# A change to a kernel

A Trainium2 kernel in raw Bass. Each change is traced through the code before it is run; then its result is given, and at the end why.

## The inputs

From the reference program:

~~~python
kernel_name = 'mk_perceiver_d2_seqx_r8_9b854c'
~~~

The reference program's inputs, by name, type and shape:

~~~text
x: float32 [128, 32, 128]
ctx_1024: float32 [128, 257, 128]
mask_1x1xSxS2_fk0: float32 [1, 1, 32, 257]
mask_BxS2_bk0: bool [128, 257]
L0_attn_w_qkv: float32 [128, 3072]
L0_attn_w_out: float32 [1024, 128]
L0_attn_b_out: float32 [128]
L0_ffn_ln1_weight: float32 [128]
L0_ffn_ln1_bias: float32 [128]
L0_ffn_ln2_weight: float32 [128]
L0_ffn_ln2_bias: float32 [128]
L0_ffn_qkv_weight: float32 [192, 128]
L0_ffn_proj_weight: float32 [128, 128]
L0_ffn_router_weight: float32 [128, 8]
L0_ffn_moe_w1: float32 [8, 128, 256]
L0_ffn_moe_w2: float32 [8, 256, 128]
L1_xattn_Wq: float32 [128, 128]
L1_xattn_Wk: float32 [128, 128]
L1_xattn_Wv: float32 [128, 128]
L1_xattn_Wo: float32 [128, 128]
L1_attn_norm_w: float32 [128]
L1_attn_Wq: float32 [128, 1024]
L1_attn_Wkv: float32 [128, 1024]
L1_attn_Wout: float32 [512, 128]
L1_attn_q_gamma: float32 [16, 64]
L1_attn_k_gamma: float32 [8, 64]
L1_ffn_w1s: float32 [128, 512]
L1_ffn_w2s: float32 [128, 512]
L1_ffn_w3s: float32 [512, 128]
L1_ffn_W1: float32 [8, 128, 512]
L1_ffn_W2: float32 [8, 128, 512]
L1_ffn_W3: float32 [8, 512, 128]
L1_ffn_Wg: float32 [128, 8]
~~~

## The kernel

This version passes the check below. Parts that the changes do not touch are left out, as marked.

~~~python
from contextlib import ExitStack
import numpy as np
import concourse.bass as bass
from concourse import mybir
ALU = mybir.AluOpType
ACT = mybir.ActivationFunctionType
F32 = mybir.dt.float32
U8 = mybir.dt.uint8
U32 = mybir.dt.uint32
AX = mybir.AxisListType.X
P = 128
B, S, D = 128, 32, 128
NT = B * S // P
# ... lines 14 to 19 left out
ST = NT + 8
NR = 20
# ... lines 22 to 33 left out
def wait(eng, sem, value):
    if isinstance(value, int) and value <= 0:
        return
    eng.wait_ge(sem, value)
# ... lines 38 to 41 left out
def ts(t, w):
    return bass.ds(t * w, w)
# ... lines 44 to 60 left out
def residual_tile(dve, k, t, add, chain, done, late=1):
# ... lines 62 to 96 left out
def stage_ctx_glu(nc, k, x, ident, ctxN, ctx_last, ahead):
    NC, LAST = 2, J - 1
    JF = NC * P
    with ExitStack() as ctx:
        def sb(name, shape, dt=F32):
            return ctx.enter_context(nc.sbuf_tensor("glu_" + name, shape, dt))
# ... lines 103 to 111 left out
        xT = [sb(f"xT{i}", [P, P]) for i in range(2)]
# ... lines 113 to 115 left out
        pX, pG, pY, pH = k.bank[0], k.bank[5], k.bank[6], k.bank[7]
        pC = k.bank[1:5]
        FIRST = WAYS
        GROUPS = ((0, FIRST), (4, 12), (12, 22), (22, 32))
# ... lines 120 to 140 left out
        added = sem("residual_chain")
# ... lines 142 to 145 left out
        def _(sp):
# ... lines 147 to 152 left out
            def load_x(g):
                lo, hi = GROUPS[g]
# ... lines 155 to 185 left out
            def transpose(t, slot):
                pe.wait_ge(normed, t + 1)
                wait(pe, xt_ready, t)
                pe.transpose(pX[:, 0:P], xn[slot % 2][:, :], k.ident[:, :]).then_inc(turned, 1)
# ... lines 190 to 282 left out
        def _(dve):
            def look(t, slot):
                dve.bn_stats(x_stats[slot][:, :], k.X[:, t, :]).then_inc(stats, 1)
# ... lines 286 to 374 left out
def spread(ap, n):
    return ap.unsqueeze(2).broadcast_to([ap.shape[0], ap.shape[1], n])
def stage_linear_attention(nc, k, w, wo, bo, ahead):
# ... lines 378 to 382 left out
    with ExitStack() as ctx:
        def sb(name, shape, dt=F32):
            return ctx.enter_context(nc.sbuf_tensor("lin_" + name, shape, dt))
# ... lines 386 to 390 left out
        xT = [sb(f"xT{i}", [P, P]) for i in range(2)]
# ... lines 392 to 428 left out
        added = sem("residual_chain")
# ... lines 430 to 440 left out
        def _(pe):
# ... lines 442 to 510 left out
            def body(t, slot, first, last):
# ... lines 512 to 514 left out
                for h in range(2):
                    before = (t, 0) if h else (t - 1, 1)
# ... lines 517 to 546 left out
        def _(act):
# ... lines 548 to 574 left out
            def body(t, slot, first, last):
                if first:
                    x_copy(t, slot)
                for h in range(2):
                    u = unit(t, h)
                    before = (t, 0) if h else (t - 1, 1)
# ... lines 581 to 683 left out
def stage_clamped_attention(nc, k, w_q, w_kv, wo, gam, nw, mask, empty, slots, ahead):
# ... lines 685 to 690 left out
    with ExitStack() as ctx:
        def sb(name, shape, dt=F32):
            return ctx.enter_context(nc.sbuf_tensor("gqa_" + name, shape, dt))
# ... lines 694 to 701 left out
        xT = [sb(f"xT{i}", [P, P]) for i in range(2)]
# ... lines 703 to 732 left out
        added = sem("residual_chain")
# ... lines 734 to 1023 left out
def stage_norm_transpose(nc, k, name, src, rows, wb=None, wr=None, hidden=False):
    with ExitStack() as ctx:
        def sb(nm, shape, dt=F32):
            return ctx.enter_context(nc.sbuf_tensor(f"{name}_{nm}", shape, dt))
        def sem(nm):
            return k.semaphore(f"{name}_{nm}")
        pT, pL = k.bank[0:3], k.bank[3]
# ... lines 1031 to 1058 left out
        def _(dve):
            for t in range(NT):
                dve.tensor_scalar(rows[:, t, 0:D], src[:, t, :], k.MV[:, t, 0:1], rstd[:, t:t + 1],
                                  ALU.subtract, ALU.mult).then_inc(normed, 1)
# ... lines 1063 to 1065 left out
def stage_batch_attention(nc, k, w_q, w_k, w_v, hdiag, cadd):
    G, QH, HD = 4, 4, 8
    W, AT0 = 32, 24
    VB = 2 * AT0 + HD
    SCALE = HD ** -0.5
    with ExitStack() as ctx:
        def sb(name, shape, dt=F32):
            return ctx.enter_context(nc.sbuf_tensor("bat_" + name, shape, dt))
# ... lines 1074 to 1082 left out
        ones = sb("ones_between_zeros", [P, VB])
# ... lines 1084 to 1087 left out
        pS, pT, pO, pF = k.bank[0:4], k.bank[4:6], k.bank[6], k.bank[7]
# ... lines 1089 to 1092 left out
        ones_set, scaled = sem("ones_set"), sem("head_diag_scaled")
        staged, f_made, kept = sem("ln_staged"), sem("qkv_made"), sem("rows_kept")
# ... lines 1095 to 1105 left out
        def _(pe):
# ... lines 1107 to 1137 left out
            def body(s, slot, first, last):
                if first:
                    warm_up(pe, k, pO, 4)
                    pe.wait_ge(ones_set, 4)
# ... lines 1142 to 1160 left out
        def _(act):
# ... lines 1162 to 1174 left out
            def t_copy(s, slot, g):
                act.wait_ge(t_made, G * s + g + 1)
                wait(act, pv_made, s - 1)
                act.activation(pt[slot][g][:, :], pT[g % 2][:, :], ACT.Copy).then_inc(t_copied, 1)
            def keep_row(t):
                act.activation(k.HID[:, t, :], k.X[:, t, :], ACT.Identity, bias=k.SHIFT[:, ts(t, 1)],
                               scale=k.RSTD[:, ts(t, 1)]).then_inc(kept, 1)
            def body(s, slot, first, last):
                if first:
                    act.wait_ge(ones_set, 4)
# ... lines 1185 to 1206 left out
        def _(pool):
# ... lines 1208 to 1210 left out
            def spread_k(s, slot):
                pool.wait_ge(qk_copied, s + 1)
                wait(pool, s_made, G * (s - 1))
                pool.tensor_tensor(kb[slot][:, :, :], qk[slot][:, 1, :].unsqueeze(1).broadcast_to([P, QH, P]),
                                   spread(hscaled[:, :], P), ALU.mult).then_inc(k_spread, 1)
            def shift(s, g):
                pool.wait_ge(s_max, QH * (G * s + g + 1))
                pool.tensor_tensor(sx[g][:, :, :], sx[g][:, :, :], spread(mx[g][:, :], P),
                                   ALU.subtract).then_inc(s_shifted, 1)
            def body(s, slot, first, last):
                if first:
                    stage(s, slot)
                    for i in range(2):
                        pool.memset(va[i][:, :, :], 0.0).then_inc(ones_set, 1)
                    pool.memset(ones[:, :], 0.0).then_inc(ones_set, 1)
                    pool.wait_ge(ones_set, 3)
                    pool.memset(ones[:, AT0:AT0 + HD], 1.0).then_inc(ones_set, 1)
# ... lines 1228 to 1240 left out
        def _(dve):
# ... lines 1242 to 1249 left out
            def o_norm(s, slot):
                dve.wait_ge(pv_made, s + 1)
                dve.reciprocal(rs[slot][:, :], pO[:, RC]).then_inc(recip, 1)
# ... lines 1253 to 1262 left out
def stage_projection(nc, k, w, wb, wr, kept):
# ... lines 1264 to 1266 left out
    with ExitStack() as ctx:
        def sb(name, shape, dt=F32):
            return ctx.enter_context(nc.sbuf_tensor("prj_" + name, shape, dt))
# ... lines 1270 to 1272 left out
        pY, pT, pL = k.bank[0:4], k.bank[4:6], k.bank[6]
# ... lines 1274 to 1313 left out
        def _(act):
# ... lines 1315 to 1317 left out
            def copy(g):
                act.wait_ge(turned, g + 1)
                act.activation(k.LT[:, span(g), :], pT[g % 2][:, :].rearrange("p (t n) -> p t n", n=P), ACT.Identity,
                               bias=wb[:, 1:2], scale=wb[:, 0:1]).then_inc(copied, 1)
# ... lines 1322 to 1327 left out
        def _(dve):
# ... lines 1329 to 1338 left out
            def norm(g):
                dve.wait_ge(rooted, g + 1)
                dve.reciprocal(k.RSTD[:, span(g)], k.SD[:, span(g)]).then_inc(rstd_ready, 1)
                dve.wait_ge(rstd_ready, g + 1)
                wait(dve, turned, g - 1)
                for i, t in enumerate(tiles(g)):
                    dve.tensor_scalar(row(g, i), k.HID[:, t, :], k.MV[:, t, 0:1], k.RSTD[:, t:t + 1],
                                      ALU.subtract, ALU.mult).then_inc(normed, 1)
# ... lines 1347 to 1354 left out
        def _(pool):
            for g in range(NG):
                pool.wait_ge(hid_added, g + 1)
                pool.tensor_tensor(k.X[:, span(g), :], k.X[:, span(g), :], k.HID[:, span(g), :], ALU.add)\
                    .then_inc(summed, 1)
                if g < KEPT:
                    pool.wait_ge(normed, W * g + W)
# ... lines 1362 to 1377 stand in the diff
    SHARE, PLACE = D, D + 1
    with ExitStack() as ctx:
        def sb(name, shape, dt=F32):
            return ctx.enter_context(nc.sbuf_tensor("moe_" + name, shape, dt))
        sems, scope = [], ExitStack()
        def sem(name):
# ... lines 1384 to 1390 stand in the diff
        acc = [sb(f"prefix{i}", [P, NT, E]) for i in range(2)]
        need, full = sb("tokens_of", [P, E]), sb("tiles_compared", [P, E, NR])
        ends = [sb(f"ends{i}", [P, E]) for i in range(2)]
        spot, picks = sb("spot", [P, NR, E]), sb("picked_spot", [P, NR, E])
        spots = [sb(f"slot_float{c}", [P, NR]) for c in range(2)]
        slots = [sb(f"slot{c}", [P, NR], U32) for c in range(2)]
# ... lines 1397 to 1407 stand in the diff
        h_made, gelued, y_made, added, stats = (sem(n) for n in ("h_made", "gelu_done", "y_made", "added", "stats"))
        numbered, slots_known, tiles_known = sem("rows_numbered"), sem("slots_known"), sem("tiles_known")
        scattered = k.semaphore("moe_rows_scattered")
        pool_waited, paired, joined = (sem(n) for n in ("pool_waited", "results_paired", "results_added"))
        fetched = [sem(f"results_landed{g}") for g in range(len(GROUPS))]
        landed = [sem(f"rows_landed{i}") for i in range(WAYS)]
        stored = [k.semaphore(f"moe_y_stored{i}") for i in range(OUTS)]
        turned, xt_ready, picked, th_made, t_gelued, ty_made, y_scaled = (sem(n) for n in (
# ... lines 1416 to 1433 left out
        def _(sp):
            clear_stale(sp, k)
            sp.wait_ge(scattered, 16 * 2 * NR)
            def again(before, t, slot, stores):
                sp.wait_ge(turned, before + 1)
                sp.wait_ge(stored[slot % OUTS], 16 * stores)
                sp.dma_start(xr[slot][:, :], rows[ts(t, P), :]).then_inc(landed[slot], 16)
            for slot in range(WAYS):
                sp.dma_start(xr[slot][:, :], rows[ts(slot, P), :]).then_inc(landed[slot], 16)
# ... lines 1443 to 1447 left out
            for g, (lo, hi) in enumerate(GROUPS):
                for c, dst in enumerate((k.HID, k.AT)):
                    of = results[c * NR * P:(c + 1) * NR * P, :].rearrange("(p t) d -> p t d", t=NR)
                    sp.dma_start(dst[:, lo:hi, :], of[:, lo:hi, :]).then_inc(fetched[g], 16)
# ... lines 1452 to 1457 stand in the diff
            for c in range(2):
                pool.wait_ge(slots_known, c + 1)
                for t in range(NR):
                    pool.indirect_dma_start(rows, bass.IndirectOffsetOnAxis(slots[c][:, t:t + 1], 0), kept[c][:, t, :],
                                            None).then_inc(scattered, 16)
            def body(t, slot):
                pool.wait_ge(y_scaled, t + 1)
                pool.sem_inc(pool_waited, 1)
                pool.indirect_dma_start(results, bass.IndirectOffsetOnAxis(xr[slot][:, PLACE:PLACE + 1].bitcast(U32), 0),
                                        yo[slot % OUTS][:, :], None).then_inc(stored[slot % OUTS], 16)
            tiles(pool, body)
            for g, (lo, hi) in enumerate(GROUPS):
                pool.wait_ge(fetched[g], 32)
# ... lines 1471 to 1495 stand in the diff
                    for e in range(E):
                        n = E * i + e
# ... lines 1498 to 1505 stand in the diff
                wait(pe, xt_ready, t - 1)
                pe.transpose(pX[slot % 2][:, 0:P], xr[slot][:, 0:D], k.ident[:, :]).then_inc(turned, 1)
            def slot_h(t, slot):
                pe.wait_ge(xt_ready, t + 1)
# ... lines 1510 to 1525 stand in the diff
                    transpose(t, slot)
                if not ends_at(t):
                    transpose(t + 1, (slot + 1) % WAYS)
                slot_h(t, slot)
# ... lines 1530 to 1533 left out
            dense(range(EARLY), True)
            pe.wait_ge(gelued, NF * E * EARLY)
            pe.wait_ge(added, TB * E * EARLY)
# ... lines 1537 to 1539 left out
            dense(range(EARLY, len(DENSE)), False)
        @block.scalar
        def _(act):
            def dense(some):
                for i in some:
                    for e in range(E):
                        n = E * i + e
                        wait(act, y_made, n - 1)
                        for c in range(NF):
                            act.wait_ge(h_made, NF * n + c + 1)
                            act.activation(ge[e % 2][:, c, :], pH[e % 2][c][:, :], ACT.Gelu_apprx_tanh).then_inc(gelued, 1)
            def x_copy(t, slot):
                act.wait_ge(turned, t + 1)
                wait(act, th_made, t - 1)
                act.activation(xT[slot % 2][:, :], pX[slot % 2][:, 0:P], ACT.Identity, bias=wb[:, 1:2],
                               scale=wb[:, 0:1]).then_inc(xt_ready, 1)
            def body(t, slot):
# ... lines 1557 to 1560 left out
                act.wait_ge(th_made, t + 1)
                wait(act, ty_made, t - 1)
                act.activation(tg[slot % 2][:, :], pT[slot % 2][:, 0:F], ACT.Gelu_apprx_tanh).then_inc(t_gelued, 1)
            act.wait_ge(shifted, 1)
            act.activation(pr[:, :, :], pr[:, :, :], ACT.Exp).then_inc(exped, 1)
            dense(range(EARLY))
            tiles(act, body)
            dense(range(EARLY, len(DENSE)))
        @block.vector
        def _(dve):
            count = [0]
            def link(ins):
# ... lines 1573 to 1609 stand in the diff
            link(dve.tensor_copy(need[:, :], ends[0][:, :]))
            d, n = 1, 0
            while d < E:
                link(dve.tensor_copy(ends[1 - n][:, 0:d], ends[n][:, 0:d]))
                link(dve.tensor_tensor(ends[1 - n][:, d:], ends[n][:, d:], ends[n][:, 0:E - d], ALU.add))
                d, n = 2 * d, 1 - n
            link(dve.tensor_tensor(need[:, :], ends[n][:, :], need[:, :], ALU.subtract))
# ... lines 1617 to 1631 stand in the diff
            dve.tensor_scalar(tile_expert[:, :], te[:, :], float(E - 1), None, ALU.min).then_inc(tiles_known, 1)
            looked = [0]
            def look(lo, hi):
                for t in range(lo, hi):
                    dve.bn_stats(k.BNS[:, t, :], k.X[:, t, :]).then_inc(stats, 1)
                looked[0] += hi - lo
                aggregate(dve, k, stats, looked[0], lo, hi)
            def take(i, e):
                n = E * i + e
                dve.wait_ge(y_made, n + 1)
                for m in range(TB):
                    t = DENSE[i] * TB + m
                    if e:
                        dve.wait_ge(added, TB * n - TB + m + 1)
                    dve.scalar_tensor_tensor(out=k.X[:, t, :], in0=pY[e % BANKS][:, m * D:(m + 1) * D],
                                             scalar=k.COMB[:, t, e:e + 1], in1=k.X[:, t, :],
# ... lines 1648 to 1655 stand in the diff
                dve.tensor_scalar(yo[slot % OUTS][:, :], pZ[slot % 2][:, 0:D], xr[slot][:, SHARE:SHARE + 1], None,
                                  ALU.mult).then_inc(y_scaled, 1)
            def body(t, slot):
                if begins(t):
                    pick(t, slot)
# ... lines 1661 to 1666 left out
            def join(g, lo, hi):
                dve.wait_ge(paired, g + 1)
                dve.tensor_tensor(k.X[:, lo:hi, :], k.X[:, lo:hi, :], k.HID[:, lo:hi, :], ALU.add).then_inc(joined, 1)
                dve.wait_ge(joined, g + 1)
                look(lo, hi)
            for i in range(EARLY):
                for e in range(E):
# ... lines 1674 to 1689 stand in the diff
    TB = 4
    NB, FIRST = NT // TB, 6
    WAYS = 6
    GROUPS = ((0, 8), (8, 16), (16, 24), (24, 28), (28, 32))
    v1, v2, v3 = shared
    with ExitStack() as ctx:
        def sb(name, shape, dt=F32):
            return ctx.enter_context(nc.sbuf_tensor(name, shape, dt))
# ... lines 1698 to 1701 left out
        ones = sb("top_ones", [P, P])
        sel, tmp = sb("top_selected", [P, NT, E]), sb("top_tmp", [P, NT, E])
        acc = [sb(f"top_prefix{i}", [P, NT, E]) for i in range(2)]
        top = sb("top_top", [P, NT])
        need, full = sb("top_tokens_of", [P, E]), sb("top_tiles_compared", [P, E, NT])
# ... lines 1707 to 1712 left out
        xT = [sb(f"slt_xT{i}", [P, P]) for i in range(2)]
        ta = [sb(f"slt_gelu{i}", [P, F]) for i in range(2)]
        tg = [sb(f"slt_gh_T{i}", [P, F]) for i in range(2)]
        we = [sb(f"slt_w{i}", [P, 2, F]) for i in range(2)]
        yo = [sb(f"slt_y{i}", [P, D]) for i in range(2)]
        pA, pB, pSY, pT = k.bank[0:2], k.bank[2:4], k.bank[4:6], k.bank[4:6]
        pR, pC, pY = k.bank[6], k.bank[7], k.bank[6:8]
        chain, ones_set, sel_ready, ranked, slots_known = (sem(n) for n in (
            "chain", "ones_set", "selected_ready", "ranks_made", "slots_known"))
        a_made, b_made, gelued, gated, sy_made, added = (sem(n) for n in (
            "a_made", "b_made", "gelu_done", "gated", "shared_y_made", "shared_added"))
        scattered, summed, kept = sem("rows_scattered"), sem("results_added"), sem("out_stored")
        numbered, pool_waited = sem("rows_numbered"), sem("pool_waited")
        gathered = [sem(f"results_landed{g}") for g in range(len(GROUPS))]
        landed = [sem(f"rows_landed{i}") for i in range(WAYS)]
        stored = [sem(f"y_stored{i}") for i in range(2)]
        turned, xt_ready, picked, h_made, t_gelued, t_gated, y_made, y_copied = (sem(n) for n in (
# ... lines 1730 to 1733 left out
        def _(sp):
            def load(t, slot):
                sp.dma_start(xr[slot][:, :], rows[ts(t, P), :]).then_inc(landed[slot], 16)
# ... lines 1737 to 1740 left out
            def again(before, t, w, stores):
                sp.wait_ge(turned, before + 1)
# ... lines 1743 to 1753 left out
            for g, (lo, hi) in enumerate(GROUPS):
                sp.dma_start(res[:, lo:hi, :], of_tokens[:, lo:hi, :]).then_inc(gathered[g], 16)
            rows_of = out.rearrange("(t b) s h -> (b s) t h", b=BT)
            for g, (lo, hi) in enumerate(GROUPS):
                sp.wait_ge(summed, g + 1)
                sp.dma_start(rows_of[:, lo:hi, :], k.X[:, lo:hi, :]).then_inc(kept, 16)
            sp.wait_ge(kept, 16 * len(GROUPS))
        @block.gpsimd
        def _(pool):
            pool.memset(ones[:, :], 1.0).then_inc(ones_set, 1)
            pool.tensor_copy(k.XN[:, :, D:D + 1].bitcast(U32), tokens[:, :].unsqueeze(2)).then_inc(numbered, 1)
            pool.wait_ge(numbered, 1)
            pool.wait_ge(slots_known, 1)
# ... lines 1767 to 1776 left out
        def _(pe):
# ... lines 1778 to 1783 left out
            def shared_y(b, c):
                pe.wait_ge(gated, b * NF + c + 1)
                if c == 0:
                    wait(pe, added, TB * (b - 1))
# ... lines 1788 to 1792 left out
            def ranks():
                pe.wait_ge(ones_set, 1)
                pe.wait_ge(sel_ready, 1)
                pe.matmul(pR[:, 0:NT * E], low[:, :], sel[:, :, :], start=True, stop=True)
                pe.matmul(pC[:, 0:NT * E], ones[:, :], sel[:, :, :], start=True, stop=True).then_inc(ranked, 1)
            def transpose(t, slot):
                pe.wait_ge(landed[slot], 16 * (t // WAYS + 1) if isinstance(t, int) else
                           16 * ((t - slot) // WAYS + 1))
                wait(pe, xt_ready, t - 1)
                pe.transpose(pT[slot % 2][:, 0:P], xr[slot][:, 0:D], k.ident[:, :]).then_inc(turned, 1)
            def h(t, slot):
                pe.wait_ge(xt_ready, t + 1)
                pe.wait_ge(picked, t + 1)
# ... lines 1806 to 1839 left out
            pe.wait_ge(added, TB * FIRST)
            pe.wait_ge(slots_known, 1)
# ... lines 1842 to 1851 left out
        def _(act):
# ... lines 1853 to 1856 left out
            def x_copy(t, slot):
                act.wait_ge(turned, t + 1)
                wait(act, h_made, 2 * (t - 1))
                act.activation(xT[slot % 2][:, :], pT[slot % 2][:, 0:P], ACT.Copy).then_inc(xt_ready, 1)
# ... lines 1861 to 1883 left out
        def _(dve):
            count = [0]
            def link(ins):
                ins.then_inc(chain, 1)
                count[0] += 1
                dve.wait_ge(chain, count[0])
# ... lines 1890 to 1895 left out
            def add(b):
                dve.wait_ge(sy_made, NF * b + NF)
                dve.tensor_tensor(k.X[:, ts(b, TB), :], k.X[:, ts(b, TB), :],
                                  pSY[b % 2][:, :].rearrange("p (i d) -> p i d", d=D), ALU.add).then_inc(added, TB)
            def sum_results(g, lo, hi):
                dve.wait_ge(gathered[g], 16)
                dve.wait_ge(added, hi)
                dve.tensor_tensor(k.X[:, lo:hi, :], k.X[:, lo:hi, :], res[:, lo:hi, :], ALU.add).then_inc(summed, 1)
            def pick(t, slot):
                e = dve.value_load(k.TE[0:1, ts(t, 1)], min_val=0, max_val=E - 1)
                wait(dve, h_made, 2 * (t - 1))
                dve.tensor_copy(we[slot % 2][:, :, :], w12[:, ts(e, 2), :]).then_inc(picked, 1)
            def body(t, slot, first, last):
                if first:
                    dve.wait_ge(slots_known, 1)
# ... lines 1911 to 1920 left out
            dve.sem_inc(sel_ready, 1)
            gate(0, 0)
            dve.wait_ge(ranked, 1)
            in_tile = pC[:, 0:NT * E].rearrange("p (t e) -> p t e", e=E)
# ... lines 1925 to 1955 left out
            dve.tensor_copy(k.SLOT[:, :], top[:, :]).then_inc(slots_known, 1)
# ... lines 1957 to 1973 left out
def stage_cross_attention(nc, k, d, preloaded, ahead):
# ... lines 1975 to 1977 left out
    with ExitStack() as ctx:
        def sb(name, shape, dt=F32):
            return ctx.enter_context(nc.sbuf_tensor("xat_" + name, shape, dt))
# ... lines 1981 to 1989 left out
        xT = [sb(f"xT{i}", [P, P]) for i in range(2)]
# ... lines 1991 to 2018 left out
        kept, ck_ready, mkept, padded, mb_ready, negated = (sem(n) for n in (
# ... lines 2020 to 2026 left out
        y_made, added = sem("y_made"), sem("residual_chain")
# ... lines 2028 to 2052 left out
        def _(pe):
# ... lines 2054 to 2112 left out
            def body(t, slot, first, last):
# ... lines 2114 to 2166 left out
                if last:
# ... lines 2168 to 2172 left out
                    pe.wait_ge(added, 2 * (t - 1) + 1)
# ... lines 2174 to 2185 left out
        def _(act):
            def x_copy(t, slot, at):
                act.wait_ge(turned, t + 1)
                wait(act, q_made, t - 1)
                act.activation(xT[slot][:, :], unit_bank(*at)[:, 0:P], ACT.Copy).then_inc(xt_ready, 1)
# ... lines 2191 to 2206 left out
            def p_copy(t, slot, j):
# ... lines 2208 to 2210 left out
                act.activation(pl[j % 2][:, :, :], spread(sx[j % 2][:, :, LAST], 32), ACT.Copy).then_inc(p_spread, 1)
# ... lines 2212 to 2241 left out
        def _(pool):
            def spread_r(t, slot, j):
# ... lines 2244 to 2246 left out
                pool.tensor_tensor(rw[j % 2][:, :, :], spread(rs[j % 2][:, :], 32),
                                   hrow[:, :].unsqueeze(1).broadcast_to([P, G, 32]), ALU.mult).then_inc(r_spread, 1)
            def read_pad(t, slot):
                pool.wait_ge(pad_landed[slot], 16 * (half(t, slot) + 1))
                pool.sem_inc(pool_waited, 1)
                pool.tensor_scalar(keep[:, :, :], pad[slot][:, :, :], -1.0, 1.0, ALU.mult, ALU.add).then_inc(kept, 1)
                pool.tensor_scalar(mp[:, :, :], pad[slot][:, :, :], PADDED, 0.0, ALU.mult, ALU.add).then_inc(padded, 1)
            def keep_mask(t, slot):
                pool.wait_ge(kept, t + 1)
# ... lines 2256 to 2277 left out
            def body(t, slot, first, last):
                if first:
                    pool.wait_ge(pad_landed[slot], 16)
                    pool.tensor_scalar(keep[:, :, :], pad[slot][:, :, :], -1.0, 1.0, ALU.mult, ALU.add).then_inc(kept, 1)
                    pool.wait_ge(kept, 1)
# ... lines 2283 to 2305 left out
        def _(dve):
            def norm(t, slot):
                wait(dve, turned, t - 1)
                dve.tensor_scalar(xn[slot][:, :], k.X[:, t, :], k.MV[:, t, 0:1], k.RSTD[:, ts(t, 1)],
                                  ALU.subtract, ALU.mult).then_inc(normed, 1)
# ... lines 2311 to 2337 left out
            def reciprocal(t, slot, j):
                u = BT * t + j
                dve.wait_ge(s_exp, G * u + G)
                wait(dve, r_spread, u - 1)
                dve.reciprocal(rs[j % 2][:, :], sm[j % 2][:, :]).then_inc(recip, 1)
# ... lines 2343 to 2365 left out
            def body(t, slot, first, last):
                if first:
# ... lines 2368 to 2372 left out
                    dve.wait_ge(kept, 1)
# ... lines 2374 to 2426 left out
def build(nc, a, out):
    with ExitStack() as ctx:
        k = Core(nc, ctx)
        def sb(name, shape, dt=F32):
            return ctx.enter_context(nc.sbuf_tensor(name, shape, dt))
        k.psum = ctx.enter_context(nc.psum_tensor("bank", [P, 8, 512], F32))
        k.bank = [k.psum[:, i, :] for i in range(8)]
# ... lines 2434 to 2443 left out
        k.COMB = sb("expert_shares", [P, NT, 8])
        gqa = [sb("gqa_w_q", [P, 2, 512]), sb("gqa_w_kv", [P, 2, 512]), sb("gqa_w_out", [P, 4, D]),
               sb("gqa_gamma", [P, 2, 6]), sb("gqa_norm_w", [P, 1]), sb("gqa_causal", [P, S])]
        low, down = sb("earlier_rows", [P, P]), sb("countdown", [P, 8])
        with ExitStack() as early:
            def eb(name, shape):
                return early.enter_context(nc.sbuf_tensor(name, shape, F32))
            lin = [eb("lin_w_qkv", [P, 3, 2, 512]), eb("lin_w_out", [P, 8, D]), eb("lin_b_out", [P, D])]
            bat = [eb("bat_w_q", [P, P]), eb("bat_w_k", [P, P]), eb("bat_w_v", [P, 32]), eb("bat_head_diag", [P, 4]),
# ... lines 2453 to 2459 stand in the diff
                ("q_table", [P, 2, 2 * P]), ("cos_k", [P, J]), ("sin_k", [P, J]), ("head_in_group", [P, 4]),
                ("mask", [P, J]), ("head_of_row", [P, 32]))]
            for_linear = [(lin[0][:, :, :, :], a["lin_wqkv"]), (lin[1][:, :, :], a["lin_wout"]),
                          (lin[2][:, :], a["lin_bout"][0].partition_broadcast(P))]
            for_batch = [(t[:, :], a[n]) for t, n in zip(
# ... lines 2465 to 2471 stand in the diff
            for_clamped = [(t[tuple(slice(None) for _ in t.shape)], a[n]) for t, n in zip(
                gqa, ("gqa_wq", "gqa_wkv", "gqa_wout", "gqa_gamma", "gqa_normw", "causal"))]
            stage_ctx_glu(nc, k, a["x"], a["ident"], a["ctxN"], a["ctx_last"], for_linear)
            deviation_phase(nc, k, "ln2")
            stage_linear_attention(nc, k, *lin, for_batch + for_experts + for_cross)
            with ExitStack() as moe:
                k.HID = moe.enter_context(nc.sbuf_tensor("hidden", [P, NT, D], F32))
                k.LT = moe.enter_context(nc.sbuf_tensor("ln_T", [P, NT, P], F32))
                k.AT = moe.enter_context(nc.sbuf_tensor("attn_T", [P, NT, P], F32))
                deviation_phase(nc, k, "ln3", twice=True)
                stage_norm_transpose(nc, k, "ln3b", k.X, k.AT, ln_b, hidden=True)
# ... lines 2483 to 2489 stand in the diff
        k.TE = sb("expert_of_tile", [P, ST], U32)
        counts, router = sb("counts", [P, ST]), sb("glx_router", [P, 8])
        tokens = sb("token_numbers", [P, NT], U32)
        w12, w3 = sb("expert_w12", [P, 16, 512]), sb("expert_w3", [P, 8 * 512])
        shared = [sb("shared_w1", [P, 512]), sb("shared_w2", [P, 512]), sb("shared_w3", [P, 4, D])]
        for_last = [(counts[:, :], a["counts"]), (tokens[:, :], a["token_numbers"]), (router[:, :], a["glx_router"]),
# ... lines 2496 to 2500 left out
        k.LT, k.XN = sb("ln6_T", [P, NT, P]), sb("rows_normed", [P, NT, D + 1])
        deviation_phase(nc, k, "ln6")
        stage_norm_transpose(nc, k, "ln6a", k.X, k.XN, wr=router)
        stage_routed_experts(nc, k, low, down, counts, shared, w12, w3, tokens, a["slot_rows"], a["token_results"], out)
# ... lines 2505 to 2509 left out
def layouts(i):
# ... lines 2511 to 2523 left out
    o["lin_bout"] = g["L0_attn_b_out"].reshape(1, D)
    o["causal"] = (row[:, None] % S <= np.arange(S)[None]).astype(np.float32)
    order = [half * 8 + 2 * (2 * (c // 2) + r) + c % 2 for half in range(2) for c in range(4) for r in range(2)]
    o["gqa_wq"] = g["L1_attn_Wq"].reshape(D, 16, 64)[:, order].reshape(D, 2, 512)
    o["gqa_wkv"] = g["L1_attn_Wkv"].reshape(D, 2, 2, 256).transpose(0, 2, 1, 3).reshape(D, 2, 512)
    o["gqa_wout"] = g["L1_attn_Wout"].reshape(4, P, D).transpose(1, 0, 2)
    qg = g["L1_attn_q_gamma"][order].reshape(2, 4, P)
    kg = g["L1_attn_k_gamma"].reshape(2, 2, P)
    o["gqa_gamma"] = np.concatenate([qg, kg], 1).transpose(2, 0, 1)
    o["gqa_normw"] = g["L1_attn_norm_w"].reshape(D, 1)
    qkv = g["L0_ffn_qkv_weight"].reshape(4, 48, D)
    o["bat_wq"] = qkv[:, 0:32].reshape(P, D).T
    o["bat_wk"] = np.tile(qkv[:, 32:40], (1, 4, 1)).reshape(P, D).T
    o["bat_wv"] = qkv[:, 40:48].reshape(32, D).T
    o["bat_wproj"] = g["L0_ffn_proj_weight"].T
    o["bat_head_diag"] = ((row[:, None] % 32) // 8 == np.arange(4)[None]).astype(np.float32)
    o["bat_causal"] = np.where(row[:, None] >= row[None], 0.0, -1e30).astype(np.float32)
    o["moe_ln1"] = np.stack([g["L0_ffn_ln1_weight"], g["L0_ffn_ln1_bias"]], 1)
    o["moe_ln2"] = np.stack([g["L0_ffn_ln2_weight"], g["L0_ffn_ln2_bias"]], 1)
# ... lines 2543 to 2550 stand in the diff
    unused = np.zeros((NS * P, D + 2), np.float32)
    unused.view(np.uint32)[:, D + 1] = 2 * NR * P + np.arange(NS * P)
    o["moe_empty"] = unused
    o["counts"] = np.tile(np.arange(ST, dtype=np.float32), (P, 1))
    o["token_numbers"] = (row[:, None] * NT + np.arange(NT)[None]).astype(np.uint32)
    empty = np.zeros((ST * P, D + 1), np.float32)
    empty.view(np.uint32)[:, D] = NT * P + np.arange(ST * P)
    o["empty_rows"] = empty
    o["glx_router"] = g["L1_ffn_Wg"]
    o["glx_w12"] = np.stack([g["L1_ffn_W1"], g["L1_ffn_W2"]], 1).transpose(2, 0, 1, 3).reshape(P, 16, 512)
    o["glx_w3"] = g["L1_ffn_W3"].reshape(8, 4, P, D).transpose(2, 0, 1, 3).reshape(P, -1)
    o["glx_shared1"], o["glx_shared2"] = g["L1_ffn_w1s"][None], g["L1_ffn_w2s"][None]
    o["glx_shared3"] = g["L1_ffn_w3s"].reshape(1, 4, P, D).transpose(0, 2, 1, 3)
    swap = np.arange(P) ^ 1
# ... lines 2565 to 2567 left out
    inv = (1.0 / 10000.0 ** (np.arange(0, 8, 2, dtype=np.float32) / 8)).astype(np.float32)
    angle = np.arange(J, dtype=np.float32)[:, None] * np.concatenate([inv, inv])[None]
# ... lines 2570 to 2590 left out
    for name, shape in (("moe_rows", (NS * P, D + 2)), ("moe_results", (2 * NR * P + NS * P, D)), ("slot_rows", (ST * P, D + 1)), ("token_results", (NT * P + ST * P, D))):
# ... lines 2592 to 2595 left out
~~~

## The check

Each version is built for the chip and then run in the instruction-level simulator with its race detector on. The run must end, and the outputs must be finite and agree with the reference within bounds. A version can fail by a data race, a semaphore race, a deadlock, NaN or inf, wrong values, a read of memory that it has not written, or a refusal by the build. The simulator fills memory that was never written with NaN and refuses most reads of bytes that still belong to an earlier tile. The race detector takes semaphore waits and drains, with what follows from them, as order. Queue order serves between TensorE's matmuls and transposes, except in the row-tile case below; on another engine it does not order a compute instruction's write after an earlier compute instruction's read, whatever the distance. It also counts as data races, when nothing orders them, two engines on one PSUM bank and 32-partition quadrant, reads included; two matmuls from different row tiles of one tiling mode into one bank and quadrant; and two Pool instructions in which different Q7 cores both read or both write the same 16 partitions, the cores being counted from each operand's start partition. A wait on an engine's compute instruction covers its earlier compute instructions. Most reads of SBUF or PSUM bytes last written under another tensor's name are refused, padding included.

## Change 1, to the kernel above

~~~diff
--- before.py
+++ after.py
@@ -1362,16 +1362,17 @@
                     pool.tensor_copy(kept[1][:, span(g), 0:D], kept[0][:, span(g), 0:D]).then_inc(doubled, 1)
 def first_of(dve, link, tmp, onehot, values, top, down):
     link(dve.tensor_tensor(tmp, values, spread(top, 8), ALU.is_equal))
-    link(dve.tensor_tensor(tmp, tmp, down.unsqueeze(1).broadcast_to([P, NT, 8]), ALU.mult))
+    link(dve.tensor_tensor(tmp, tmp, down.unsqueeze(1).broadcast_to([P, top.shape[1], 8]), ALU.mult))
     link(dve.tensor_reduce(top, tmp, AX, ALU.max))
     link(dve.tensor_tensor(onehot, tmp, spread(top, 8), ALU.is_equal))
-def stage_experts_two(nc, k, low, down, at, places, kept, wb, w1, w2, rows, results):
+def stage_experts_two(nc, k, low, down, at, places, kept, wb, wp, rows, results):
     E, F = 8, 256
     CAP = -(-(B * S * 2 * 5) // (E * 4))
     NF = F // P
     TB = 4
     DENSE = tuple(range(NR // TB, NT // TB))
     EARLY = 2
+    LATE = 4
     BANKS = 4
     WAYS, OUTS = 8, 4
     GROUPS = ((0, 8), (8, 16), (16, NR))
@@ -1384,7 +1385,7 @@
             sems.append(scope.enter_context(nc.semaphore("moe_" + name)))
             return sems[-1]
         ge = [sb(f"gelu{i}", [P, NF, TB * P]) for i in range(2)]
-        ones = sb("ones", [P, P])
+        ones, minus = sb("ones", [P, P]), sb("minus_ones", [P, P])
         top, top2, tot = sb("top", [P, NT]), sb("top2", [P, NT]), sb("total", [P, NT])
         pr, tmp, sel = (sb(n, [P, NT, E]) for n in ("probs", "tmp", "selected"))
         oh = [sb(f"onehot{c}", [P, NT, E]) for c in range(2)]
@@ -1397,11 +1398,13 @@
         past, te, tile_expert = sb("tiles_past", [P, NS, E]), sb("tile_count", [P, NS]), sb("tile_expert", [P, NS], U32)
         xr = [sb(f"slot_row{i}", [P, D + 2]) for i in range(WAYS)]
         xT = [sb(f"slot_xT{i}", [P, P]) for i in range(2)]
-        we = [sb(f"picked_w1{i}", [P, F]) for i in range(2)]
+        we = [sb(f"picked_w{i}", [P, 2 * F]) for i in range(4)]
         tg = [sb(f"slot_gelu{i}", [P, F]) for i in range(2)]
         yo = [sb(f"slot_y{i}", [P, D]) for i in range(OUTS)]
         pH, pY = (k.bank[0:2], k.bank[2:4]), k.bank[4:8]
-        pR, pC = k.bank[7][:, 0:NT * E], k.bank[7][:, NT * E:2 * NT * E]
+        PARTS = ((0, NR), (NR, NT))
+        pR = [k.bank[7][:, 2 * lo * E:(lo + hi) * E] for lo, hi in PARTS]
+        pC = [k.bank[7][:, (lo + hi) * E:2 * hi * E] for lo, hi in PARTS]
         pX, pT, pZ = k.bank[0:2], k.bank[2:4], k.bank[6:8]
         ones_set, chain, exped, sel_ready, ranked, shifted, known = (sem(n) for n in (
             "ones_set", "chain", "exp_done", "selected_ready", "ranks_made", "shifted", "shares_known"))
@@ -1452,6 +1455,7 @@
         @block.gpsimd
         def _(pool):
             pool.memset(ones[:, :], 1.0).then_inc(ones_set, 1)
+            pool.memset(minus[:, :], -1.0).then_inc(ones_set, 1)
             for c in range(2):
                 pool.tensor_copy(kept[c][:, :, PLACE:PLACE + 1].bitcast(U32), places[:, c, :].unsqueeze(2)).then_inc(numbered, 1)
             pool.wait_ge(numbered, 2)
@@ -1471,25 +1475,27 @@
                 pool.tensor_tensor(k.HID[:, lo:hi, :], k.HID[:, lo:hi, :], k.AT[:, lo:hi, :], ALU.add).then_inc(paired, 1)
         @block.tensor
         def _(pe):
-            def ranks():
-                pe.wait_ge(ones_set, 1)
-                pe.wait_ge(sel_ready, 1)
-                pe.matmul(pR, low[:, :], sel[:, :, :], start=True, stop=True)
-                pe.matmul(pC, ones[:, :], sel[:, :, :], start=True, stop=True).then_inc(ranked, 1)
+            def ranks(part):
+                lo, hi = PARTS[part]
+                pe.wait_ge(ones_set, 2)
+                pe.wait_ge(sel_ready, part + 1)
+                pe.matmul(pR[part], low[:, :], sel[:, lo:hi, :], start=True, stop=False)
+                pe.matmul(pR[part], minus[:, :], sel[:, lo:hi, :], start=False, stop=True)
+                pe.matmul(pC[part], ones[:, :], sel[:, lo:hi, :], start=True, stop=True).then_inc(ranked, 1)
             def h(n, b, e):
                 wait(pe, gelued, NF * (n - 1))
                 for c in range(NF):
-                    pe.matmul(pH[e % 2][c][:, :], w1[:, e * F + c * P:e * F + (c + 1) * P], k.LT[:, ts(b, TB), :],
+                    pe.matmul(pH[e % 2][c][:, :], wp[:, 2 * e * F + c * P:2 * e * F + (c + 1) * P], k.LT[:, ts(b, TB), :],
                               start=True, stop=True).then_inc(h_made, 1)
             def y(n, e):
                 pe.wait_ge(gelued, NF * n + NF)
                 wait(pe, added, TB * (n - BANKS + 1))
                 if n == BANKS - 1:
-                    pe.wait_ge(known, 1)
+                    pe.wait_ge(known, 2)
                 for i in range(TB):
                     for c in range(NF):
                         m = pe.matmul(pY[e % BANKS][:, i * D:(i + 1) * D], ge[e % 2][:, c, i * P:(i + 1) * P],
-                                      w2[:, (e * NF + c) * D:(e * NF + c + 1) * D], start=(c == 0), stop=(c == NF - 1))
+                                      wp[:, (2 * e + 1) * F + c * D:(2 * e + 1) * F + (c + 1) * D], start=(c == 0), stop=(c == NF - 1))
                 m.then_inc(y_made, 1)
             def dense(some, ranking):
                 for i in some:
@@ -1498,8 +1504,8 @@
                         h(n, DENSE[i], e)
                         if e or i != some[0]:
                             y(n - 1, (e - 1) % E)
-                        if ranking and i == 0 and e == 2:
-                            ranks()
+                        if ranking and i == 0 and 1 <= e < 3:
+                            ranks(e - 1)
                 y(E * some[-1] + E - 1, E - 1)
             def transpose(t, slot):
                 pe.wait_ge(landed[slot], 16 * (turns(t, slot, WAYS) + 1))
@@ -1510,16 +1516,15 @@
                 pe.wait_ge(picked, t + 1)
                 wait(pe, t_gelued, t - 1)
                 for c in range(NF):
-                    m = pe.matmul(pT[slot % 2][:, c * P:(c + 1) * P], we[slot % 2][:, c * P:(c + 1) * P], xT[slot % 2][:, :],
+                    m = pe.matmul(pT[slot % 2][:, c * P:(c + 1) * P], we[slot % 4][:, c * P:(c + 1) * P], xT[slot % 2][:, :],
                                   start=True, stop=True)
                 m.then_inc(th_made, 1)
             def slot_y(t, slot):
-                e = pe.value_load(tile_expert[0:1, ts(t, 1)], min_val=0, max_val=E - 1)
                 pe.wait_ge(t_gelued, t + 1)
                 wait(pe, y_scaled, t - 1)
                 for c in range(NF):
                     m = pe.matmul(pZ[slot % 2][:, 0:D], tg[slot % 2][:, c * P:(c + 1) * P],
-                                  w2[:, bass.ds(e * F + c * D, D)], start=(c == 0), stop=(c == NF - 1))
+                                  we[slot % 4][:, F + c * D:F + (c + 1) * D], start=(c == 0), stop=(c == NF - 1))
                 m.then_inc(ty_made, 1)
             def body(t, slot):
                 if begins(t):
@@ -1573,37 +1578,57 @@
                 ins.then_inc(chain, 1)
                 count[0] += 1
                 dve.wait_ge(chain, count[0])
+            def choose(lo, hi):
+                p, o0, o1, c = pr[:, lo:hi, :], oh[0][:, lo:hi, :], oh[1][:, lo:hi, :], k.COMB[:, lo:hi, :]
+                a, b, sums, t = top[:, lo:hi], top2[:, lo:hi], tot[:, lo:hi], tmp[:, lo:hi, :]
+                link(dve.tensor_reduce(sums, p, AX, ALU.add))
+                link(dve.reciprocal(sums, sums))
+                link(dve.tensor_tensor(p, p, spread(sums, E), ALU.mult))
+                link(dve.tensor_reduce(a, p, AX, ALU.max))
+                link(dve.tensor_copy(sums, a))
+                first_of(dve, link, t, o0, p, a, down[:, :])
+                link(dve.scalar_tensor_tensor(out=c, in0=o0, scalar=-2.0, in1=p, op0=ALU.mult, op1=ALU.add))
+                link(dve.tensor_reduce(b, c, AX, ALU.max))
+                link(dve.tensor_tensor(sums, sums, b, ALU.add))
+                first_of(dve, link, t, o1, c, b, down[:, :])
+                dve.tensor_tensor(sel[:, lo:hi, :], o0, o1, ALU.add).then_inc(sel_ready, 1)
+            def share(part, lo, hi):
+                dve.wait_ge(sel_ready, part + 1)
+                link(dve.reciprocal(tot[:, lo:hi], tot[:, lo:hi]))
+                link(dve.tensor_tensor(pr[:, lo:hi, :], pr[:, lo:hi, :], spread(tot[:, lo:hi], E), ALU.mult))
+                link(dve.tensor_tensor(pr[:, lo:hi, :], pr[:, lo:hi, :], sel[:, lo:hi, :], ALU.mult))
+            def rank(part, lo, hi, before):
+                n = hi - lo
+                dve.wait_ge(ranked, part + 1)
+                link(dve.tensor_copy(acc[0][:, lo:hi, :], pC[part].rearrange("p (t e) -> p t e", e=E)))
+                if before is not None:
+                    link(dve.tensor_tensor(acc[0][:, lo, :], acc[0][:, lo, :], before, ALU.add))
+                d, a = 1, 0
+                while d < n:
+                    link(dve.tensor_copy(acc[1 - a][:, lo:lo + d, :], acc[a][:, lo:lo + d, :]))
+                    link(dve.tensor_tensor(acc[1 - a][:, lo + d:hi, :], acc[a][:, lo + d:hi, :], acc[a][:, lo:hi - d, :],
+                                           ALU.add))
+                    d, a = 2 * d, 1 - a
+                link(dve.tensor_tensor(tmp[:, lo:hi, :], acc[a][:, lo:hi, :], pR[part].rearrange("p (t e) -> p t e", e=E),
+                                       ALU.add))
+                dve.scalar_tensor_tensor(out=k.COMB[:, lo:hi, 0:E], in0=tmp[:, lo:hi, :], scalar=float(CAP),
+                                         in1=pr[:, lo:hi, :], op0=ALU.is_lt, op1=ALU.mult).then_inc(known, 1)
+                dve.wait_ge(known, part + 1)
+                return acc[a][:, hi - 1, :]
+            def slot_numbers(c):
+                link(dve.tensor_tensor(picks[:, :, :], spot[:, :, :], oh[c][:, 0:NR, :], ALU.mult))
+                link(dve.tensor_reduce(spots[c][:, :], picks[:, :, :], AX, ALU.add))
+                link(dve.tensor_tensor(picks[:, :, :], k.COMB[:, 0:NR, :], oh[c][:, 0:NR, :], ALU.mult))
+                link(dve.tensor_reduce(kept[c][:, :, SHARE], picks[:, :, :], AX, ALU.add))
+                dve.tensor_copy(slots[c][:, :], spots[c][:, :]).then_inc(slots_known, 1)
             link(dve.tensor_reduce(top[:, :], k.LG[:, :, :], AX, ALU.max))
             dve.tensor_tensor(pr[:, :, :], k.LG[:, :, :], spread(top[:, :], E), ALU.subtract).then_inc(shifted, 1)
             dve.wait_ge(exped, 1)
-            link(dve.tensor_reduce(tot[:, :], pr[:, :, :], AX, ALU.add))
-            link(dve.reciprocal(tot[:, :], tot[:, :]))
-            link(dve.tensor_tensor(pr[:, :, :], pr[:, :, :], spread(tot[:, :], E), ALU.mult))
-            link(dve.tensor_reduce(top[:, :], pr[:, :, :], AX, ALU.max))
-            link(dve.tensor_copy(tot[:, :], top[:, :]))
-            first_of(dve, link, tmp[:, :, :], oh[0][:, :, :], pr[:, :, :], top[:, :], down[:, :])
-            link(dve.scalar_tensor_tensor(out=k.COMB[:, :, :], in0=oh[0][:, :, :], scalar=-2.0, in1=pr[:, :, :],
-                                          op0=ALU.mult, op1=ALU.add))
-            link(dve.tensor_reduce(top2[:, :], k.COMB[:, :, :], AX, ALU.max))
-            link(dve.tensor_tensor(tot[:, :], tot[:, :], top2[:, :], ALU.add))
-            first_of(dve, link, tmp[:, :, :], oh[1][:, :, :], k.COMB[:, :, :], top2[:, :], down[:, :])
-            dve.tensor_tensor(sel[:, :, :], oh[0][:, :, :], oh[1][:, :, :], ALU.add).then_inc(sel_ready, 1)
-            dve.wait_ge(sel_ready, 1)
-            link(dve.reciprocal(tot[:, :], tot[:, :]))
-            link(dve.tensor_tensor(pr[:, :, :], pr[:, :, :], spread(tot[:, :], E), ALU.mult))
-            link(dve.tensor_tensor(pr[:, :, :], pr[:, :, :], sel[:, :, :], ALU.mult))
-            dve.wait_ge(ranked, 1)
-            in_tile = pC.rearrange("p (t e) -> p t e", e=E)
-            link(dve.tensor_copy(acc[0][:, :, :], in_tile))
-            d, a = 1, 0
-            while d < NT:
-                link(dve.tensor_copy(acc[1 - a][:, 0:d, :], acc[a][:, 0:d, :]))
-                link(dve.tensor_tensor(acc[1 - a][:, d:, :], acc[a][:, d:, :], acc[a][:, 0:NT - d, :], ALU.add))
-                d, a = 2 * d, 1 - a
-            link(dve.tensor_tensor(tmp[:, :, :], acc[a][:, :, :], in_tile, ALU.subtract))
-            link(dve.tensor_tensor(tmp[:, :, :], tmp[:, :, :], pR.rearrange("p (t e) -> p t e", e=E),
-                                   ALU.add))
-            link(dve.tensor_scalar(need[:, :], acc[a][:, NR - 1, :], 1.0 / P, None, ALU.mult))
+            choose(*PARTS[0])
+            share(0, *PARTS[0])
+            choose(*PARTS[1])
+            counts = rank(0, *PARTS[0], None)
+            link(dve.tensor_scalar(need[:, :], counts, 1.0 / P, None, ALU.mult))
             link(dve.tensor_tensor(full[:, :, :], spread(need[:, :], NR),
                                    at[:, 0:NR].unsqueeze(1).broadcast_to([P, E, NR]), ALU.is_gt))
             link(dve.tensor_reduce(ends[0][:, :], full[:, :, :], AX, ALU.add))
@@ -1617,15 +1642,10 @@
             link(dve.tensor_scalar(need[:, :], need[:, :], float(P), None, ALU.mult))
             link(dve.tensor_tensor(spot[:, :, :], tmp[:, 0:NR, :], need[:, :].unsqueeze(1).broadcast_to([P, NR, E]),
                                    ALU.add))
-            link(dve.tensor_scalar(tmp[:, :, :], tmp[:, :, :], float(CAP), None, ALU.is_lt))
-            dve.tensor_tensor(k.COMB[:, :, 0:E], pr[:, :, :], tmp[:, :, :], ALU.mult).then_inc(known, 1)
-            dve.wait_ge(known, 1)
-            for c in range(2):
-                link(dve.tensor_tensor(picks[:, :, :], spot[:, :, :], oh[c][:, 0:NR, :], ALU.mult))
-                link(dve.tensor_reduce(spots[c][:, :], picks[:, :, :], AX, ALU.add))
-                link(dve.tensor_tensor(picks[:, :, :], k.COMB[:, 0:NR, :], oh[c][:, 0:NR, :], ALU.mult))
-                link(dve.tensor_reduce(kept[c][:, :, SHARE], picks[:, :, :], AX, ALU.add))
-                dve.tensor_copy(slots[c][:, :], spots[c][:, :]).then_inc(slots_known, 1)
+            slot_numbers(0)
+            share(1, *PARTS[1])
+            rank(1, *PARTS[1], counts)
+            slot_numbers(1)
             link(dve.tensor_tensor(past[:, :, :], ends[n][:, :].unsqueeze(1).broadcast_to([P, NS, E]),
                                    spread(at[:, 0:NS], E), ALU.is_le))
             link(dve.tensor_reduce(te[:, :], past[:, :, :], AX, ALU.add))
@@ -1648,8 +1668,8 @@
                                              op0=ALU.mult, op1=ALU.add).then_inc(added, 1)
             def pick(t, slot):
                 e = dve.value_load(tile_expert[0:1, ts(t, 1)], min_val=0, max_val=E - 1)
-                wait(dve, th_made, t - 1)
-                dve.tensor_copy(we[slot % 2][:, :], w1[:, ts(e, F)]).then_inc(picked, 1)
+                wait(dve, ty_made, t - 3)
+                dve.tensor_copy(we[slot % 4][:, :], wp[:, bass.ds(e * 2 * F, 2 * F)]).then_inc(picked, 1)
             def y_scale(t, slot):
                 dve.wait_ge(ty_made, t + 1)
                 wait(dve, stored[slot % OUTS], 16 * turns(t, slot, OUTS))
@@ -1674,16 +1694,15 @@
                     take(i, e)
             dve.wait_ge(tiles_known, 1)
             tiles(dve, body)
-            lo, mid, hi = NR, TB * DENSE[EARLY], NT
             dve.wait_ge(added, TB * E * EARLY)
-            look(lo, mid)
+            look(NR, TB * DENSE[EARLY])
             for i in range(EARLY, len(DENSE)):
                 for e in range(E):
                     take(i, e)
-                    if i == len(DENSE) - 1 and 4 <= e < 4 + len(GROUPS):
-                        join(e - 4, *GROUPS[e - 4])
-            dve.wait_ge(added, TB * E * len(DENSE))
-            look(mid, hi)
+                    if i == len(DENSE) - 1 and LATE <= e < LATE + len(GROUPS):
+                        join(e - LATE, *GROUPS[e - LATE])
+                dve.wait_ge(added, TB * E * (i + 1))
+                look(TB * DENSE[i], TB * DENSE[i] + TB)
 def stage_routed_experts(nc, k, low, down, at, shared, w12, w3, tokens, rows, results, out):
     E, F = 8, 512
     NF = F // P
@@ -2453,7 +2472,7 @@
                    eb("bat_causal_add", [P, P])]
             wproj = eb("prj_w", [P, D])
             ln_b, ln_d, router = eb("ln3b_weight_bias", [P, 2]), eb("ln3d_weight_bias", [P, 2]), eb("moe_router", [P, 8])
-            moe_w = [eb("moe_w1", [P, 8 * 256]), eb("moe_w2", [P, 8 * 2 * D])]
+            moe_w = eb("moe_w", [P, 8 * 512])
             at, places = eb("moe_counts", [P, NS]), early.enter_context(nc.sbuf_tensor("moe_places", [P, 2, NR], U32))
             xat = [eb("xat_" + n, shape) for n, shape in (
                 ("w_q", [P, P]), ("w_q_swapped", [P, P]), ("w_k", [P, P]), ("w_v", [P, P]), ("w_out", [P, P]),
@@ -2465,7 +2484,7 @@
                 bat + [wproj, ln_b, ln_d, router, low, down],
                 ("bat_wq", "bat_wk", "bat_wv", "bat_head_diag", "bat_causal", "bat_wproj", "moe_ln1", "moe_ln2",
                  "moe_router", "earlier", "countdown"))]
-            for_experts = [(moe_w[0][:, :], a["moe_w1"]), (moe_w[1][:, :], a["moe_w2"]), (at[:, :], a["moe_counts"]),
+            for_experts = [(moe_w[:, :], a["moe_w"]), (at[:, :], a["moe_counts"]),
                            (places[:, :, :], a["moe_places"]), (a["moe_rows"], a["moe_empty"])]
             for_cross = [(t[tuple(slice(None) for _ in t.shape)], a["xat_" + n]) for t, n in zip(
                 xat, ("wq", "wq_rot", "wk", "wv", "wo", "q_table", "cos_k", "sin_k", "head_in_group", "mask", "head_of_row"))]
@@ -2483,7 +2502,7 @@
                 stage_batch_attention(nc, k, *bat)
                 kept = [moe.enter_context(nc.sbuf_tensor(f"moe_rows_kept{c}", [P, NR, D + 2], F32)) for c in range(2)]
                 stage_projection(nc, k, wproj, ln_d, router, kept)
-                stage_experts_two(nc, k, low, down, at, places, kept, ln_d, *moe_w, a["moe_rows"], a["moe_results"])
+                stage_experts_two(nc, k, low, down, at, places, kept, ln_d, moe_w, a["moe_rows"], a["moe_results"])
             deviation_phase(nc, k, "ln4")
             stage_cross_attention(nc, k, a, xat, for_clamped)
         k.SLOT = sb("slot_of_token", [P, NT], U32)
@@ -2543,8 +2562,9 @@
     o["moe_router"] = g["L0_ffn_router_weight"]
     o["earlier"] = (row[:, None] < row[None]).astype(np.float32)
     o["countdown"] = np.tile(np.arange(8, 0, -1, dtype=np.float32), (P, 1))
-    o["moe_w1"] = g["L0_ffn_moe_w1"].transpose(1, 0, 2).reshape(P, -1)
-    o["moe_w2"] = g["L0_ffn_moe_w2"].reshape(8, 2, P, D).transpose(2, 0, 1, 3).reshape(P, -1)
+    o["moe_w"] = np.concatenate([g["L0_ffn_moe_w1"].transpose(1, 0, 2),
+                                 g["L0_ffn_moe_w2"].reshape(8, 2, P, D).transpose(2, 0, 1, 3).reshape(P, 8, -1)],
+                                axis=2).reshape(P, -1)
     o["moe_counts"] = np.tile(np.arange(NS, dtype=np.float32), (P, 1))
     o["moe_places"] = (np.arange(2)[None, :, None] * NR * P + row[:, None, None] * NR
                        + np.arange(NR)[None, None]).astype(np.uint32)
~~~

### Trace

1. Hunks in order.
- `first_of`: the broadcast length becomes `top.shape[1]`, so partial tile ranges work.
- Signature and constants: `wp` replaces `w1` and `w2`, and `LATE = 4` is added.
- Buffers: new `minus` [P, P]; `we` goes from two [P, 256] to four [P, 512]; `pR`, `pC` become two-part lists over bank 7.
- Pool: a second memset raises `ones_set` to 2.
- PE: `ranks(part)` uses three matmuls and increments `ranked` once per part; `h`, `y` index `wp`; `y` waits `known` 2; `ranks(0)` at e=1 and `ranks(1)` at e=2; the slot stages read `we[slot % 4]`.
- DVE: `choose`, `share`, `rank`, `slot_numbers` replace straight-line code; `pick` copies 512 columns and waits `ty_made`; the final `look` moves into the loop.
- Host and build: `moe_w` interleaves both weights per expert.

2. Weight layout. `moe_w` concatenates w1 (256 columns) and w2 (2 × 128) per expert, 512 each. `h` reads `2 * e * F + c * P`, which is 512e + 128c, the w1 half. `y` reads `(2 * e + 1) * F + c * D`, which is 512e + 256 + 128c, the w2 half. For e=7, c=1 the end is 7·512 + 256 + 256 = 4096, exactly the width. `pick` takes `bass.ds(e * 2 * F, 2 * F)`, and `slot_y` reads `F + c * D` inside it. The values agree.

3. Space. `minus` adds 512 B and `we` goes from 2048 B to 8192 B, so about 6.5 KiB per partition more; `moe_w` keeps 16 KiB. Allocations in left-out lines prevent a total, so this stays unmeasured.

4. `we` rotation. Does `pick(t)` overwrite a buffer still read? The previous user of `we[t % 4]` is t-4, last read by `slot_y(t-4)`, whose increment makes `ty_made` t-3. `wait(dve, ty_made, t - 3)` is exactly that. `slot_y(t)` follows `slot_h(t)`, which waits `picked` t+1. PE no longer loads the expert number in `slot_y`, and no other printed PE line needs it. The rotation is ordered.

5. `ones_set`. Both memsets precede `pe.wait_ge(ones_set, 2)`, which needs both increments, so either completion order gives the same meaning. `minus` is written before its only reader.

6. Bank 7 columns. With E=8, `pR[0]` is 0:160, `pC[0]` 160:320, `pR[1]` 320:416 and `pC[1]` 416:512. The 512 fp32 columns fill one bank. `ranks` opens `pR[part]` with start, accumulates `minus`, then starts `pC[part]`. A start clears written bits over the bank but not data, and each accumulation directly follows its own start, so the sums are right.

7. Prefix arithmetic. `rank(0)`: n=20, d = 1, 2, 4, 8, 16, five rounds, a=1, returning `acc[1][:, 19, :]`. `rank(1)`: n=12, four rounds, a=0, with `before` added at tile 20 of `acc[0]`, a region `rank(0)` did not use. The inclusive prefix plus low minus ones gives the same exclusive rank as before. `counts` remains intact because part 1 touches only 20:32. `spot` reads `tmp[:, 0:NR, :]` before `rank(1)` writes tiles 20:32. The values are sound.

8. Progress. PE: e=1 issues `h(1)`, `y(0)`, `ranks(0)`; e=2 issues `h(2)`, `y(1)`, `ranks(1)`; e=4 reaches `y(3)`, which waits `known` 2. DVE needs `ranked` 1 and 2, both issued ahead of `y(3)`. ACT waits only for `shifted` before its exponent. No cycle appears.

9. Are DVE reads of bank 7 kept apart from PE writes there? DVE issues `choose(*PARTS[0])` (`sel_ready` 1), `share(0, ...)`, `choose(*PARTS[1])` (`sel_ready` 2), then `rank(0, ...)`. The first access there is `dve.wait_ge(ranked, part + 1)`, value 1, followed by `tensor_copy(acc[0][:, lo:hi, :], pC[part]...)`, a read of bank 7 columns 160:320 on all 128 partitions. The later `tensor_tensor` in `rank(0)` reads `pR[0]`, also bank 7.

10. On PE, `ranks(1)` waits `ones_set` 2 and `pe.wait_ge(sel_ready, 2)`, then writes bank 7 columns 320:512 on all partitions. `sel_ready` reaches 2 at the end of `choose(1)`, just before DVE starts `rank(0)`. DVE waits only for `ranked` 1, which `ranks(0)` supplied alone. So writing and reading become free at about the same time.

11. Could another wait order them? For DVE to be second, it would have to wait for `ranked` 2 or for a later PE increment; the wait for `ranked` 2 stands only in `rank(1)`, and DVE waits for no later PE increment before this read. For PE to be second, it would need something raised after `rank(0)`: `known` 1 is raised there, but PE's wait on `known` is for value 2 inside `y(3)`, after `ranks(1)`. `h(2)` and `y(1)` wait on `gelued` and on `added` with non-positive values, and GELU depends on `h_made`, `y_made` and the exponent. None follows `rank(0)`. The accesses are unordered.

12. Do disjoint columns save it? The Trainium skill's PSUM page states that two engines on one bank and 32-partition quadrant collide even at disjoint columns, and that guarding must go by bank × quadrant. The check counts the same. In the earlier version a single `ranked` increment followed both matmuls, so neither rank matmul's write to the bank could be outstanding when DVE read it.

13. Remaining places. `rank(1)` waits `ranked` 2 and `y(3)` waits `known` 2, so those bank 7 accesses are ordered. DENSE is (5, 6, 7) and EARLY 2, so the closing loop runs once, i=2, with `look(28, 32)` after `added` 96, as before; joins fall at e = 4, 5, 6.

14. Weighing. The missing order between `ranks(1)` and `rank(0)` exists on every schedule, since no semaphore path connects them. Space is the only earlier risk and cannot be totalled. The forecast is a PSUM bank 7 conflict between PE and DVE, reported as a data race.

Verdict before the run: it fails with a data race (chance of passing: 5 in 100).

### Result

The version failed with a data race.

~~~text
PsumBankConflict: PSUM bank conflict (core 0): PE WRITE(bank) and the earlier DVE READ(bank) both use PSUM bank 7, partitions 0-31, and nothing orders them: the earlier instruction is DVE instruction #2244 and engine PE is only synchronized with DVE instructions through #2243.
Prior Instruction I-6998 : DVE TensorCopy wait:S[moe_ranks_made]>=1 out=[dt.float32@moe_prefix0_set:[[256, 128], [1, 160]]] in=[dt.float32@bank_set+3744:[[4096, 128], [1, 160]]]  update:S[moe_chain]++1
Current Instruction I-6011 :  PE Matmult wait:S[moe_selected_ready]>=2 out=[dt.float32@bank_set+3904:[[4096, 128], [1, 96]]] in=[dt.float32@moe_selected_set+160:[[256, 128], [1, 96]], dt.float32@earlier_rows_set:[[128, 128], [1, 128]]] start_tensor_calc=True stop_tensor_calc=False tile_size=(128, 128) tile_position=(0, 0) 
~~~

## Trying a fix

Steps 9 to 12 found it. Offset 3744 is 7·512 + 160, `pC[0]`, read by DVE #2244 after `moe_ranks_made` 1; offset 3904 is 7·512 + 320, `pR[1]`, written by PE after `moe_selected_ready` 2. A repair can order them; DVE's wait does so without holding PE behind `known`.

~~~diff
--- before.py
+++ after.py
@@ -1600,5 +1600,5 @@
             def rank(part, lo, hi, before):
                 n = hi - lo
-                dve.wait_ge(ranked, part + 1)
+                dve.wait_ge(ranked, len(PARTS))
                 link(dve.tensor_copy(acc[0][:, lo:hi, :], pC[part].rearrange("p (t e) -> p t e", e=E)))
                 if before is not None:
~~~

Both calls of `rank` now wait for `ranked` 2, so every rank matmul on bank 7 has finished before DVE reads it; `y(3)` writes there only after `known` 2. No cycle arises: `choose(*PARTS[1])` raises `sel_ready` 2 before the wait, and `h(2)` and `y(1)` need nothing later from DVE. Buffers and counts are unchanged, and the build already passed on space. The remaining risk is a hidden second fault, likely only in left-out tile loops around the new `we` rotation. Chance of passing: 89 in 100.

The patched version passed the check.

The run confirms that the single wait is enough in the simulator; the patched version was not run on a chip. The patch cures the fault. It gives up the overlap of `ranks(1)` with `rank(0, ...)`, which one bank forbids, and keeps the split. `y(3)` still holds PE behind `known` 2. A wait for `known` 1 in `ranks(1)` is the other place. The forecast's doubt about the tile loops guessed at left-out lines; the run passed.

## Why change 1 failed

The deciding rule goes by bank and quadrant, not by columns: it is the check's own, and the Trainium skill's PSUM page states it for the chip. Before the change, the single `ranked` increment after the last rank matmul and the wait for `known` ahead of `y(3)` protected the bank. That page measures `PSUM_COLLISION` and wrong read data on trn2 when such accesses overlap, so on a chip the read would be at risk where the two coincide (not run).

The trace in hindsight. Steps 9 to 12 decided it, and they hold: the read released by `ranked` 1, the write released by `sel_ready` 2, and the search for a later wait that found none. Step 3 left the space total open because allocations are left out; the run got past the build, which settles that doubt for this version. Step 13's ordering of the later bank 7 accesses is consistent with the patched version, which keeps the wait for `known` 2 in `y(3)` and waits for `ranked` 2 in both calls of `rank`.

To carry over. When one PSUM computation is split into parts that are signalled separately, check that the next part's matmul does not write, without an order, the bank and 32-partition quadrant from which another engine reads the previous part; disjoint columns do not help. Either the reader waits for the last part that writes there, or the next part waits for the reader, or the parts get different banks or quadrants. Check that an added wait closes no cycle.
